# A change to a kernel

A Trainium2 kernel in raw Bass. Each change is traced through the code before it is run; then its result is given, and at the end why.

## The inputs

From the reference program:

~~~python
kernel_name = 'mk_seq_postln_d2_jaxref_r8_d6b08e'
~~~

The reference program's inputs, by name, type and shape:

~~~text
L0_attn_embedding: float32 [4, 1024, 128]
L0_attn_Wq: float32 [128, 128]
L0_attn_bq: float32 [128]
L0_attn_Wk: float32 [128, 128]
L0_attn_bk: float32 [128]
L0_attn_Wv: float32 [128, 128]
L0_attn_bv: float32 [128]
L0_attn_Wo: float32 [128, 128]
L0_attn_bo: float32 [128]
L0_ffn_wqkv: float32 [2, 128, 1536]
L0_ffn_q_scale: float32 [2, 64]
L0_ffn_k_scale: float32 [2, 64]
L0_ffn_wo: float32 [2, 512, 128]
L0_ffn_ln_g: float32 [2, 128]
L0_ffn_ln_b: float32 [2, 128]
L0_ffn_w1: float32 [2, 128, 682]
L0_ffn_b1: float32 [2, 682]
L0_ffn_w2: float32 [2, 341, 128]
L0_ffn_b2: float32 [2, 128]
L1_attn_ln_w: float32 [128]
L1_attn_ln_b: float32 [128]
L1_attn_w_q: float32 [128, 128]
L1_attn_w_kv: float32 [128, 256]
L1_attn_w_o: float32 [128, 128]
L1_attn_theta: float32 []
L1_ffn_w_gate: int32 [384, 128]
L1_ffn_w_up: int32 [384, 128]
L1_ffn_w_down: int32 [128, 384]
~~~

## The kernel

This version passes the check below. Parts that the changes do not touch are left out, as marked.

~~~python
from contextlib import ExitStack
import numpy as np
import concourse.bass as bass
from concourse import mybir
ACT = mybir.ActivationFunctionType
ALU = mybir.AluOpType
AX = mybir.AxisListType
F32 = mybir.dt.float32
BF16 = mybir.dt.bfloat16
I32 = mybir.dt.int32
P = 128
B = 4
S = 1024
D = 128
T = B * S
TILES = T // P
CH = 512
CT = CH // P
H = 16
HD = D // H
VW = 32
EPS = 1e-5
PART_PAIRS = [(0, 0), (1, 0), (2, 0), (0, 1), (1, 1), (0, 2)]
BANDS = len(PART_PAIRS) * HD
MAX_ROWS = 2
SCORE_K = BANDS + MAX_ROWS
class Step:
    def __init__(self, eng, sem, per, i, passed=None):
        self.eng, self.sem, self.per, self.i, self.n, self.passed = eng, sem, per, i, 0, passed
# ... lines 30 to 32 left out
    def wait(self):
        self.eng.wait_ge(self.sem, self.per * self.i + self.n)
# ... lines 35 to 62 left out
def pass_on(eng, passed):
    eng.sem_inc(passed, 1)
def norm_stats(nc, dve, st, stats, mv, veps, x):
    for t in range(CT):
        last = nc.vector.bn_stats(stats[:, t, :], x[:, t, :])
    st.then_wait(last)
    pass_on(dve, st.passed)
    for t in range(CT):
        last = nc.vector.bn_aggr(mv[:, t, :], stats[:, t, :])
    st.then_wait(last)
    return nc.vector.tensor_scalar(veps[:, :], mv[:, :, 1], EPS, None, ALU.add)
def phase_l0_project(nc, x, wq, bq, wk, bk, wv, bv, ident_d, q_parts, k_parts, v_all, zero_rows, zeros_d, operands):
    with ExitStack() as ctx:
        s = Scope(nc, ctx, "pj")
        ident = s.sb("ident", [P, P])
        w = {n: s.sb("w" + n, [P, D]) for n in "qkv"}
        bias = {n: s.sb("b" + n, [P, 1]) for n in "qk"}
        bqs = s.sb("bqs", [P, 1])
        bvr = s.sb("bvr", [P, D])
        X = s.sb("X", [P, 2, CT, D])
        XT = s.sb("XT", [P, 2, CH])
        F = {n: s.sb("f" + n, [P, 2, CH]) for n in "qk"}
        R = s.sb("R", [P, CH])
        PT = {n: s.sb("pt" + n, [P, 2, 3, CH], BF16) for n in "qk"}
        pT = [s.ps(f"pT{j}", [P, CH]) for j in range(2)]
        pM = {n: [s.ps(f"p{n}{j}", [P, CH]) for j in range(2)] for n in "qkv"}
        weights_in = s.sem("weights_in")
        zeroed = s.sem("zeroed")
        bias_scaled = s.sem("bias_scaled")
        cleared = s.sem("cleared")
        x_in = s.sems("x_in")
        x_turned = s.sems("x_turned")
        xt_ready = s.sems("xt_ready")
        made = {n: s.sems("made" + n) for n in "qkv"}
        taken = {n: s.sems("taken" + n) for n in "qkv"}
        split = {n: s.sems("split" + n) for n in "qk"}
        stored = {n: s.sems("stored" + n) for n in "qk"}
        dve_step = s.sem("dve_step")
        SCALE = float(HD) ** -0.5
        with nc.Block() as block:
            @block.sync
            def _(sp):
                for x_pad in zero_rows:
                    sp.dma_start(x_pad[:, 0, :], zeros_d).then_inc(zeroed, 16)
                sp.wait_ge(zeroed, 16 * len(zero_rows))
                for dst, src in ((ident[:, :], ident_d), (w["q"][:, :], wq), (w["k"][:, :], wk), (w["v"][:, :], wv),
                                 (bias["q"][:, :], column_of(bq)), (bias["k"][:, :], column_of(bk)), (bvr[:, :], row_of(bv))):
                    sp.dma_start(dst, src).then_inc(weights_in, 16)
                xr = x.rearrange("b (c t p) d -> (b c) p t d", t=CT, p=P)
                TURNS = T // CH // 2
                def load(i, j):
# ... lines 114 to 122 stand in the diff
                with sp.Fori(1, TURNS) as i:
                    for j in range(2):
                        load(i, j)
                    for j in range(2):
                        store(i - 1, j)
                for j in range(2):
                    store(TURNS - 1, j)
                for j in range(2):
                    for n in "qk":
                        sp.wait_ge(stored[n][j], 16 * TURNS)
            @block.tensor
            def _(pe):
                pe.wait_ge(weights_in, 16 * 7)
                with pe.Fori(0, T // CH // 2) as i:
                    for j in range(2):
                        pe.wait_ge(x_in[j], 16 * i + 16)
                        pe.wait_ge(xt_ready[j], i)
                        for t in range(CT):
                            last = nc.tensor.transpose(pT[j][:, t * P:(t + 1) * P], X[:, j, t, :], ident[:, :])
                        last.then_inc(x_turned[j], 1)
                    for j in range(2):
                        pe.wait_ge(xt_ready[j], i + 1)
                        for n in "qk":
                            pe.wait_ge(taken[n][j], i)
                            nc.tensor.matmul(pM[n][j][:, :], w[n][:, :], XT[:, j, :], start=True, stop=True).then_inc(made[n][j], 1)
                        pe.wait_ge(taken["v"][j], i)
                        for t in range(CT):
                            last = nc.tensor.matmul(pM["v"][j][:, t * P:(t + 1) * P], XT[:, j, t * P:(t + 1) * P], w["v"][:, :],
                                                    start=True, stop=True)
                        last.then_inc(made["v"][j], 1)
            @block.scalar
            def _(act):
                act.wait_ge(weights_in, 16 * 7)
                nc.scalar.mul(bqs[:, :], bias["q"][:, :], SCALE).then_inc(bias_scaled, 1)
                act.wait_ge(bias_scaled, 1)
                with act.Fori(0, T // CH // 2) as i:
                    for j in range(2):
                        act.wait_ge(x_turned[j], i + 1)
                        act.wait_ge(made["v"][j], i)
                        nc.scalar.copy(XT[:, j, :], pT[j][:, :]).then_inc(xt_ready[j], 1)
                    for j in range(2):
                        for n, b, scale in (("q", bqs, SCALE), ("k", bias["k"], 1.0)):
                            act.wait_ge(made[n][j], i + 1)
                            act.wait_ge(split[n][j], i)
                            act.wait_ge(stored[n][j], 16 * i)
                            nc.scalar.activation(F[n][:, j, :], pM[n][j][:, :], ACT.Identity, bias=b[:, :], scale=scale)
                            nc.scalar.activation(PT[n][:, j, 0, :], pM[n][j][:, :], ACT.Identity, bias=b[:, :], scale=scale)\
                                .then_inc(taken[n][j], 1)
            @block.vector
            def _(dve):
                dve.wait_ge(weights_in, 16 * 7)
                with dve.Fori(0, T // CH // 2) as i:
                    st = Step(dve, dve_step, 2 * 2 * 2, i)
                    for j in range(2):
                        for n in "qk":
                            dve.wait_ge(taken[n][j], i + 1)
                            dve.wait_ge(stored[n][j], 16 * i)
                            parts = PT[n][:, j]
                            st.then_wait(nc.vector.tensor_tensor(R[:, :], F[n][:, j, :], parts[:, 0, :], ALU.subtract))
                            st.then_wait(nc.vector.tensor_copy(parts[:, 1, :], R[:, :]))
                            nc.vector.tensor_tensor(parts[:, 2, :], R[:, :], parts[:, 1, :], ALU.subtract).then_inc(split[n][j], 1)
                            dve.wait_ge(split[n][j], i + 1)
                        dve.wait_ge(made["v"][j], i + 1)
                        out = v_all[:, bass.ds((2 * i + j) * CT, CT), :]
                        nc.vector.tensor_tensor(out, pM["v"][j][:, :].rearrange("p (t d) -> p t d", t=CT),
                                                bvr[:, :].rearrange("p (t d) -> p t d", t=1).broadcast_to([P, CT, D]), ALU.add)\
                            .then_inc(taken["v"][j], 1)
                    st.end()
            @block.gpsimd
            def _(pool):
                Q, K, V = operands
                for j in range(len(K)):
                    nc.gpsimd.memset(K[j][:, :, :], 1.0)
                    nc.gpsimd.memset(Q[j][:, :, :, :], 0.0)
                    nc.gpsimd.memset(V[j][:, :, :], 0.0).then_inc(cleared, 1)
                pool.wait_ge(cleared, len(K))
                for j in range(len(K)):
                    nc.gpsimd.memset(V[j][:, :, HD:HD + 1], 1.0)
def phase_l0_heads(nc, ident_d, q_parts, k_parts, v_all, attn, operands):
    UNITS = 2 * H
    NT = S // P
    HQ = S // 2
    QT = HQ // P
    ROWS = B * QT
    SLOTS = 4
    R = len(operands[0])
    with ExitStack() as ctx:
        s = Scope(nc, ctx, "hd")
        ident = s.sb("ident", [P, P])
        Q, K, V = operands
        E = [s.sb(f"E{j}", [P, B, HQ]) for j in range(SLOTS)]
        top2 = [s.sb(f"top2_{j}", [P, ROWS, 2]) for j in range(2)]
        neg = [s.sb(f"neg{j}", [P, ROWS]) for j in range(2)]
        negp = [s.sb(f"negp{j}", [ROWS, MAX_ROWS, P], BF16) for j in range(2)]
        O = s.sb("O", [P, HQ])
        inv = s.sb("inv", [P, QT, B])
        pS = [s.ps(f"pS{j}", [P, 2, HQ]) for j in range(2)]
        pX = [s.ps(f"pX{j}", [P, S // 2]) for j in range(2)]
        pO = s.ps("pO", [P, HQ])
        pT = s.ps("pT", [P, HQ])
        ident_in = s.sem("ident_in")
        loaded = s.sems("loaded", R)
        v_ready = s.sems("v_ready", R)
        scored = s.sems("scored")
        exped = s.sems("exped")
        summed = s.sems("summed", SLOTS)
        crossed = s.sems("crossed")
        topped = s.sems("topped")
        folded = s.sems("folded")
        neg_turned = s.sems("neg_turned")
        neg_high = s.sem("neg_high")
        neg_split = s.sems("neg_split")
        neg_stored = s.sems("neg_stored")
        o_ready = s.sem("o_ready")
# ... lines 237 to 243 stand in the diff
                self.n = 2 * R * i + u
                self.z = u % 2
                self.h = R * i + u // 2
                self.j = u // 2 % R
                self.round = i + u // 2 // R
                self.known = self.n if isinstance(i, int) else None
            def is_first(self):
                return self.known == 0
            def exists(self):
                return self.known is None or self.known < UNITS
        def units(eng, emit):
            def at(i, u):
                emit(Unit(i, u), Unit(i, u - 1), Unit(i, u + 1), Unit(i, u + 2))
            at(0, 0)
            turns = (UNITS - 3) // (2 * R)
            with eng.Fori(0, turns) as i:
                for u in range(1, 2 * R + 1):
                    at(i, u)
# ... lines 262 to 285 stand in the diff
                        h = R * i + j
# ... lines 287 to 293 stand in the diff
                        store_neg(0, h + 1, (h + 1) % R)
            @block.gpsimd
            def _(pool):
                for h in range(R):
                    nc.gpsimd.tensor_copy(V[h][:, :, 0:HD], v_all[:, :, h * HD:h * HD + HD]).then_inc(v_ready[h], 1)
                with pool.Fori(1, H // R) as i:
                    for j in range(R):
                        h = R * i + j
                        pool.wait_ge(summed[LAST], 2 * (NT // SLOTS) * (h - R + 1))
# ... lines 303 to 309 stand in the diff
                        pe.wait_ge(loaded[m.j], LOADS * (m.round + 1))
                    pe.wait_ge(topped[k], ROWS * m.n + q)
                    nc.tensor.matmul(pX[k][:, :], Q[m.j][:, m.z, b, t * P:(t + 1) * P],
                                     K[m.j][:, b, k * 512:(k + 1) * 512], start=True, stop=True).then_inc(crossed[k], 1)
                def turn_neg(m):
                    pe.wait_ge(folded[m.z], m.h + 1)
                    nc.tensor.transpose(pT[0:ROWS, 0:P], neg[m.z][:, :], ident[:, :]).then_inc(neg_turned[m.z], 1)
                def score(n, g, k):
                    pe.wait_ge(exped[k], NT * n.n + g)
                    for b in (2 * k, 2 * k + 1):
                        last = nc.tensor.matmul(pS[k][:, b % 2, :], K[n.j][:, b, g * P:(g + 1) * P],
                                                Q[n.j][:, n.z, b, :], start=True, stop=True)
                    last.then_inc(scored[k], 1)
                def products(n, g):
                    for k in range(2):
                        pe.wait_ge(exped[k], NT * n.n + g + 1)
                    if g == 0:
                        pe.wait_ge(o_ready, n.n)
                        pe.wait_ge(v_ready[n.j], n.round + 1)
                    for b in range(B):
                        last = nc.tensor.matmul(pO[VW * b:VW * b + VW, :], V[n.j][:, b * NT + g, :], E[g % SLOTS][:, b, :],
                                                start=(g == 0), stop=(g == NT - 1))
                    last.then_inc(summed[g % SLOTS], 1)
                def close(n):
                    pe.wait_ge(o_ready, n.n + 1)
                    for t in range(QT):
                        last = nc.tensor.transpose(pT[:, t * P:(t + 1) * P], O[:, t * P:(t + 1) * P], ident[:, :])
                    last.then_inc(o_turned, 1)
                for m in (Unit(0, 0), Unit(0, 1)):
                    for q in range(ROWS):
# ... lines 340 to 345 stand in the diff
                    for g in range(NT):
                        for k in range(2):
                            score(n, g, k)
                            if after2.exists():
                                cross(after2, 2 * g, k)
                        if g > 0:
                            products(n, g - 1)
                        elif not n.is_first():
                            products(before, NT - 1)
                        if after2.exists():
                            for k in range(2):
                                cross(after2, 2 * g + 1, k)
                        if g == 1 and after.exists():
                            if n.is_first():
                                pe.wait_ge(neg_split[0], 1)
                            else:
                                pe.wait_ge(normed, before.n)
                            turn_neg(after)
                        if g == 3 and not n.is_first():
                            if after.exists():
                                pe.wait_ge(neg_split[after.z], after.h + 1)
                            else:
                                pe.wait_ge(normed, before.n)
                            close(before)
                units(pe, unit)
                last = Unit(0, UNITS - 1)
                last.j = (H - 1) % R
                last.round = (H - 1) // R
                products(last, NT - 1)
                pe.wait_ge(normed, UNITS - 1)
# ... lines 376 to 381 stand in the diff
                    nc.scalar.copy(O[:, :], pO[:, :]).then_inc(o_ready, 1)
                def unit(n, before, after, after2):
                    for g in range(NT):
                        act.wait_ge(summed[g % SLOTS], (NT // SLOTS) * n.n + g // SLOTS)
                        for k in range(2):
                            act.wait_ge(scored[k], NT * n.n + g + 1)
                            nc.scalar.activation(E[g % SLOTS][:, 2 * k:2 * k + 2, :], pS[k][:, :, :], ACT.Exp).then_inc(exped[k], 1)
                        if g == 0 and not n.is_first():
                            take_sums(before)
                units(act, unit)
                take_sums(Unit(0, UNITS - 1))
            @block.vector
            def _(dve):
                def top(m, q):
                    if q == 0:
                        dve.wait_ge(folded[m.z], m.h)
                    for k in range(2):
                        dve.wait_ge(crossed[k], ROWS * m.n + q + 1)
                        nc.vector.tensor_reduce(top2[m.z][:, q, k:k + 1], pX[k][:, :], AX.X, ALU.max).then_inc(topped[k], 1)
                def fold(m):
                    for k in range(2):
                        dve.wait_ge(topped[k], ROWS * (m.n + 1))
                    dve.wait_ge(neg_turned[m.z], m.h)
                    nc.vector.tensor_reduce(neg[m.z][:, :], top2[m.z][:, :, :], AX.X, ALU.max, negate=True).then_inc(folded[m.z], 1)
                def split_neg(m):
                    dve.wait_ge(neg_turned[m.z], m.h + 1)
                    dve.wait_ge(neg_stored[m.z], 16 * MAX_ROWS * m.h)
                    nc.vector.tensor_copy(negp[m.z][:, 0, :], pT[0:ROWS, 0:P]).then_inc(neg_high, 1)
                    dve.wait_ge(neg_high, m.n + 1)
                    nc.vector.tensor_tensor(negp[m.z][:, 1, :], pT[0:ROWS, 0:P], negp[m.z][:, 0, :], ALU.subtract)\
                        .then_inc(neg_split[m.z], 1)
                def norm(n):
                    dve.wait_ge(o_turned, n.n + 1)
                    dve.wait_ge(normed, n.n)
                    sums = pT[:, :].rearrange("p (t b c) -> p t b c", t=QT, b=B)
                    nc.vector.reciprocal(inv[:, :, :], sums[:, :, :, HD]).then_inc(inverted, 1)
                    dve.wait_ge(inverted, n.n + 1)
                    out = attn[:, :, bass.ds(n.h * HD, HD)].rearrange("p (b z t) d -> p z t b d", b=B, z=2)[:, n.z]
                    scale = inv[:, :, :].rearrange("p t (b a) -> p t b a", a=1).broadcast_to([P, QT, B, HD])
                    nc.vector.tensor_tensor(out, sums[:, :, :, 0:HD], scale, ALU.mult).then_inc(normed, 1)
                for m in (Unit(0, 0), Unit(0, 1)):
                    for q in range(ROWS):
                        top(m, q)
                    fold(m)
                    if m.n == 0:
                        split_neg(m)
                def unit(n, before, after, after2):
                    for g in range(NT):
                        if after2.exists():
                            for q in range(g * ROWS // NT, (g + 1) * ROWS // NT):
# ... lines 432 to 440 left out
def phase_project_norm(nc, tag, attn, w_out, b_out, x_in_d, x_out_d, ident_d):
    with ExitStack() as ctx:
        s = Scope(nc, ctx, tag)
        ident = s.sb("ident", [P, P])
# ... lines 445 to 449 left out
        AT = s.sb("AT", [P, 2, CH])
# ... lines 451 to 456 left out
        pT = [s.ps(f"pT{j}", [P, CH]) for j in range(2)]
        pY = [s.ps(f"pY{j}", [P, CH]) for j in range(2)]
# ... lines 459 to 471 left out
        TURNS = T // CH // 2
        WEIGHTS = 2 + (b_out is not None)
        with nc.Block() as block:
            @block.sync
            def _(sp):
                sp.dma_start(ident[:, :], ident_d).then_inc(weights_in, 16)
# ... lines 478 to 480 left out
                rows = lambda x: x.rearrange("b (j t p) d -> b j p t d", t=CT, p=P)
                with sp.Fori(0, TURNS) as i:
                    for j in range(2):
                        sp.wait_ge(normed[j], i)
                        sp.dma_start(X[:, j], rows(x_in_d)[i, j]).then_inc(x_in[j], 16)
                    for j in range(2):
                        sp.wait_ge(normed[j], i + 1)
                        sp.dma_start(rows(x_out_d)[i, j], Z[:, j]).then_inc(stored[j], 16)
# ... lines 489 to 491 left out
            def _(pool):
                nc.gpsimd.memset(mhalf[:, :], -0.5).then_inc(mhalf_set, 1)
                pool.wait_ge(mhalf_set, 1)
                with pool.Fori(0, TURNS) as i:
                    for j in range(2):
                        pool.wait_ge(turned[j], i)
                        pass_on(pool, mhalf_set)
                        nc.gpsimd.tensor_copy(A[:, j], attn[:, bass.ds((2 * i + j) * CT, CT), :]).then_inc(staged[j], 1)
# ... lines 500 to 504 left out
            def _(pe):
                pe.wait_ge(weights_in, 16 * WEIGHTS)
                with pe.Fori(0, TURNS) as i:
                    for j in range(2):
                        pe.wait_ge(staged[j], i + 1)
                        pe.wait_ge(at_ready[j], i)
                        for t in range(CT):
                            last = nc.tensor.transpose(pT[j][:, t * P:(t + 1) * P], A[:, j, t, :], ident[:, :])
# ... lines 513 to 550 left out
WH = 8
WD = 64
# ... lines 553 to 557 left out
def phase_window_attention(nc, tag, ident_d, x_pad, w_qkv, q_scale, k_scale, w_out, tables_d, mask_d, x_out_d):
    NT = S // P
    with ExitStack() as ctx:
        s = Scope(nc, ctx, tag)
        ident = s.sb("ident", [P, P])
# ... lines 563 to 579 left out
        V = s.sb("V", [P, 2, INNER])
# ... lines 581 to 602 left out
        def reach(eng, sem, count):
            if not (isinstance(count, int) and count <= 0):
                eng.wait_ge(sem, count)
        def steps(eng, step):
            for n in range(-2, 1):
                step(n, n % 2)
            with eng.Fori(0, TILES // 2 - 2) as m:
# ... lines 610 to 615 left out
        with nc.Block() as block:
            @block.sync
            def _(sp):
                for dst, src in ((ident[:, :], ident_d), (wqkv[:, :], w_qkv), (scales[:, 0, :], row_of(q_scale)), (scales[:, 1, :], row_of(k_scale)),
                                 (tab[:, :, :, :], tables_d), (mask32[:, :, :], mask_d), (wo[:, :, :], w_out.rearrange("(a p) d -> p a d", p=P))):
                    sp.dma_start(dst, src).then_inc(weights_in, 16)
                def load_h(n, u):
                    reach(sp, turned, n - 1)
                    for half in range(2):
                        cols = slice(half * D // 2, (half + 1) * D // 2)
                        sp.dma_start(Hs[:, u, cols], x_pad[n // NT, bass.ds(n % NT * P + 1 - half, P), cols]).then_inc(h_in[u], 16)
                def load_x(n, u):
                    reach(sp, y_ready, n - 1)
                    sp.dma_start(X[:, u, :], x_pad[n // NT, bass.ds(n % NT * P + 1, P), :]).then_inc(x_in[u], 16)
# ... lines 630 to 643 left out
            def _(pe):
                pe.wait_ge(weights_in, 16 * 7)
                pe.wait_ge(cleared, 4)
                def step(n, u):
                    def turn_x():
                        pe.wait_ge(h_in[u], 32 * ((n + 2 - u) // 2 + 1))
                        reach(pe, v_ready, n + 1)
                        nc.tensor.transpose(pV[:, 0:P], Hs[:, u, :], ident[:, :]).then_inc(turned, 1)
                    if live(n):
                        pe.wait_ge(q_ready, n + 1)
                        pe.wait_ge(k_ready, n + 1)
                        for half in range(2):
# ... lines 656 to 658 left out
                            for h in range(HALF * half, HALF * half + HALF):
                                out = pS[half][:, h // 2 % 2, (h % 2) * KEYS:(h % 2 + 1) * KEYS]
                                nc.tensor.matmul(out, QT[:, h % 2, h // 2, :], KT[:, u, h // 2, :], start=True, stop=False)
                                last = nc.tensor.matmul(out, ident16[:, :], mask[:, bass.ds(n % NT, 1), :].rearrange("p a t -> p (a t)"),
# ... lines 663 to 684 left out
                    if live(n):
                        for half in range(2):
                            pe.wait_ge(scaled[half], n + 1)
                            for h in range(HALF * half, HALF * half + HALF):
                                for z in range(2):
                                    bank, c = divmod(2 * (h % HALF) + z, 4)
                                    last = nc.tensor.transpose(pS[half][:, bank, c * P:(c + 1) * P], E[:, h, z * P:(z + 1) * P], ident[:, :])
# ... lines 692 to 706 left out
                    if live(n + 1):
# ... lines 708 to 710 left out
                        for z in range(2):
                            for p in range(PAIRS):
                                last = nc.tensor.transpose(pQK[:, z, p * P:(p + 1) * P], C[:, 1 - u, z, p * P:(p + 1) * P], ident[:, :])
# ... lines 714 to 718 left out
            def _(act):
                def step(n, u):
# ... lines 721 to 751 left out
                    if live(n - 1):
                        reach(act, y_ready, n)
                        act.dma_start(x_out_d[(n - 1) // NT, bass.ds((n - 1) % NT * P, P), :], Y[:, 1 - u, :]).then_inc(stored[1 - u], 16)
                    if live(n + 1):
# ... lines 756 to 759 left out
                        for r in range(2):
                            rows = slice(WD * r, WD * r + WD)
                            last = nc.scalar.copy(QT[rows, r].rearrange("p a t -> p (a t)"), pQK[rows, 0, :])
# ... lines 763 to 794 left out
            def _(dve):
                dve.wait_ge(weights_in, 16 * 7)
                half_d = WD // 2
                for z in range(2):
# ... lines 799 to 801 left out
                    for f in range(2):
                        mine, other = slice(f * half_d, (f + 1) * half_d), slice((1 - f) * half_d, (2 - f) * half_d)
# ... lines 804 to 806 left out
                nc.vector.tensor_copy(ident16[:, :], ident[:, :]).then_inc(tab_ready, 1)
                dve.wait_ge(tab_ready, 8)
                def step(n, u):
                    if live(n):
                        for half in range(2):
                            dve.wait_ge(scored[half], n + 1)
                            reach(dve, biased[half], n)
                            sl = slice(HALF * half, HALF * half + HALF)
# ... lines 815 to 827 left out
                    if live(n):
                        for half in range(2):
                            dve.wait_ge(exped[half], n + 1)
                            reach(dve, scaled[half], n)
                            sl = slice(HALF * half, HALF * half + HALF)
# ... lines 833 to 837 left out
                    if live(n + 2):
# ... lines 839 to 842 left out
                        for z in range(2):
                            src = pQK[:, z, :].rearrange("p (h d) -> p h d", h=WH)
                            cos = C[:, u, z, :].rearrange("p (h d) -> p h d", h=WH)
                            sin = N[:, z, :].rearrange("p (h d) -> p h d", h=WH)
                            tc = tab[:, 2 * z, bass.ds(k % NT, 1), :]
                            ts = tab[:, 2 * z + 1, bass.ds(k % NT, 1), :]
                            nc.vector.tensor_tensor(cos, src, tc.broadcast_to([P, WH, WD]), ALU.mult)
                            for f in range(2):
                                mine, other = slice(f * half_d, (f + 1) * half_d), slice((1 - f) * half_d, (2 - f) * half_d)
                                last = nc.vector.tensor_tensor(sin[:, :, mine], src[:, :, other], ts[:, :, mine].broadcast_to([P, WH, half_d]),
# ... lines 853 to 868 left out
def phase_ffn(nc, tag, c, ident_d, h_pad, residuals, x_out_d, gate, norm_out, ln, hidden, weights):
# ... lines 870 to 872 left out
    CHUNKS = T // CH
    with ExitStack() as ctx:
        s = Scope(nc, ctx, tag)
        ident = s.sb("ident", [P, P])
# ... lines 877 to 882 left out
        HT = s.sb("HT", [P, 2, CH])
        G = [s.sb(f"G{k}", [P, CH]) for k in range(KT)]
        U = [s.sb(f"U{k}", [P, 2, CH]) for k in range(KT)]
# ... lines 886 to 891 left out
        pT = s.ps("pT", [P, CH])
        pG = [s.ps(f"pG{k}", [P, CH]) for k in range(KT)]
        pU = [s.ps(f"pU{k}", [P, CH]) for k in range(KT)]
        pY = s.ps("pY", [P, CH])
# ... lines 896 to 906 left out
        with nc.Block() as block:
            W = weights.place(nc, s, dict(ident=ident, wg=wg, wu=wu, wd=wd, own=own, b2r=b2r, ident_d=ident_d, ready=weights_ready,
                                          turned=weights_turned, pG=pG, width=width))
            def reach(eng, sem, count):
                if not (isinstance(count, int) and count <= 0):
                    eng.wait_ge(sem, count)
            def live(n):
                return not isinstance(n, int) or 0 <= n < CHUNKS
            def steps(eng, step):
                for n in range(-2, 1):
                    step(n, n % 2)
                with eng.Fori(0, (CHUNKS - 4) // 2) as m:
# ... lines 919 to 922 left out
            def rows(x, n):
                return x.rearrange("b (c t p) d -> b c p t d", t=CT, p=P)[n // (S // CH), n % (S // CH)]
            @block.sync
            def _(sp):
                def load_h(n, u):
                    reach(sp, turned, n - 1)
                    if ln:
                        for half in range(2):
                            cols = slice(half * D // 2, (half + 1) * D // 2)
                            sp.dma_start(Hs[:, u, :, cols], rows(h_pad[:, 1 - half:1 - half + S, cols], n)).then_inc(h_in[u], 16)
                    else:
                        sp.dma_start(Hs[:, u], rows(residuals[0], n)).then_inc(h_in[u], 16)
                def load_x(n, u):
                    reach(sp, done, n - 1)
                    for r in range(NR):
                        sp.dma_start(X[r][:, u], rows(residuals[r], n)).then_inc(x_in[u], 16)
                def store(n, u):
                    sp.wait_ge(done, n + 1)
                    sp.dma_start(rows(x_out_d, n), Z[:, u]).then_inc(stored[u], 16)
                load_h(0, 0)
                W.load(sp)
# ... lines 944 to 975 left out
            def _(pe):
                W.turn(pe)
                def step(n, u):
                    if live(n + 1):
# ... lines 980 to 984 left out
                        for t in range(CT):
                            last = nc.tensor.transpose(pT[:, t * P:(t + 1) * P], Hs[:, 1 - u, t, :], ident[:, :])
# ... lines 987 to 1024 left out
            def _(dve):
# ... lines 1026 to 1028 left out
                def step(n, u):
# ... lines 1030 to 1061 left out
                    if live(n - 1):
# ... lines 1063 to 1079 left out
                        for a, term in enumerate(adds):
# ... lines 1081 to 1097 left out
class PlainWeights:
    def __init__(self, w1, b1, w2, b2, gain, bias):
        self.src = (w1, b1, w2, b2, gain, bias)
    def place(self, nc, s, k):
# ... lines 1102 to 1104 left out
    def load(self, sp):
        k, (w1, b1, w2, b2, gain, bias) = self.k, self.src
        hidden = sum(k["width"])
        for dst, src in ((k["ident"], k["ident_d"]), (k["wg"], w1[:, hidden:2 * hidden]), (k["wu"], w1[:, 0:hidden])):
            sp.dma_start(dst[:, :], src).then_inc(k["ready"], 16)
        for t, m in enumerate(k["width"]):
            sp.dma_start(k["wd"][0:m, t, :], w2[t * P:t * P + m, :]).then_inc(k["ready"], 16)
    def load_small(self, act):
        k, (w1, b1, w2, b2, gain, bias) = self.k, self.src
# ... lines 1114 to 1116 left out
        for t, m in enumerate(k["width"]):
# ... lines 1118 to 1124 left out
class IntWeights:
    def __init__(self, w_gate, w_up, w_down):
        self.src = (w_gate, w_up, w_down)
    def place(self, nc, s, k):
# ... lines 1129 to 1135 left out
    def load(self, sp):
        k, (wg, wu, wd) = self.k, self.src
        sp.dma_start(k["ident"][:, :], k["ident_d"]).then_inc(self.raw_in, 16)
        for z, w in enumerate((wg, wu)):
            sp.dma_start(self.raw[:, z, :].rearrange("p (t d) -> p t d", d=D), w.rearrange("(t p) d -> p t d", p=P)).then_inc(self.raw_in, 16)
        sp.dma_start(self.raw[:, 2, :], wd).then_inc(self.raw_in, 16)
    def load_small(self, act):
        pass
    def prepare(self, dve):
        dve.wait_ge(self.raw_in, 16 * 4)
        self.nc.vector.tensor_copy(self.cast[:, :, :], self.raw[:, :, :]).then_inc(self.cast_done, 1)
        for z, dst in enumerate((self.k["wg"][:, :], self.k["wu"][:, :], self.k["wd"][:, :, :].rearrange("p t d -> p (t d)"))):
            dve.wait_ge(self.k["turned"], z + 1)
            self.nc.vector.tensor_copy(dst, self.k["pG"][z][:, 0:self.width]).then_inc(self.k["ready"], 1)
    def turn(self, pe):
        pe.wait_ge(self.cast_done, 1)
        for z in range(3):
            for t in range(self.width // P):
                last = self.nc.tensor.transpose(self.k["pG"][z][:, t * P:(t + 1) * P], self.cast[:, z, t * P:(t + 1) * P], self.k["ident"][:, :])
            last.then_inc(self.k["turned"], 1)
        pe.wait_ge(self.k["ready"], self.ready)
HW = HD + 1
SQ2 = HD * HD
PW = 2 * SQ2
def phase_l1_attention(nc, tag, ident_d, x_d, ln_w, ln_b, w_q, w_kv, w_o, theta, rope_d, mask1_d, mask2_d, x_out_d):
    NT = S // P
    QUARTER = HD // 2
    with ExitStack() as ctx:
        s = Scope(nc, ctx, tag)
        ident = s.sb("ident", [P, P])
# ... lines 1166 to 1176 left out
        rt = s.sb("rt", [P, 4, NT, HD])
        X = s.sb("X", [P, 2, CT, D])
        R = s.sb("R", [P, 2, CT, D])
        N = s.sb("N", [P, 2, CT, D])
        HT = s.sb("HT", [P, 2, CH])
# ... lines 1182 to 1191 left out
        QT = s.sb("QT", [P, 2, CH])
# ... lines 1193 to 1196 left out
        AT = s.sb("AT", [P, 2, CH])
# ... lines 1198 to 1203 left out
        pT = s.ps("pT", [P, CH])
        pM = [s.ps(f"pM{z}", [P, CH]) for z in range(3)]
        pF = s.ps("pF", [P, 2, CH])
        pO = s.ps("pO", [P, 2 * P])
        pZ = s.ps("pZ", [P, CH])
# ... lines 1209 to 1228 left out
        with nc.Block() as block:
            def reach(eng, sem, count):
                if not (isinstance(count, int) and count <= 0):
                    eng.wait_ge(sem, count)
            def sequences(eng, first, body):
                first()
                with eng.Fori(0, B - 1) as i:
                    body(i, True)
                body(B - 1, False)
            @block.sync
            def _(sp):
                for dst, src in ((ident[:, :], ident_d), (wqkv[:, 0:D], w_q), (wqkv[:, D:3 * D], w_kv), (wo[:, :], w_o),
# ... lines 1241 to 1243 left out
                    sp.dma_start(dst, src).then_inc(weights_in, 16)
                rows = lambda x: x.rearrange("b (j t p) d -> b j p t d", t=CT, p=P)
                def load_x(i):
                    for j in range(2):
                        reach(sp, h_normed, 2 * i)
                        sp.dma_start(X[:, j], rows(x_d)[i, j]).then_inc(x_in[j], 16)
                def body(i, more):
                    if more:
                        load_x(i + 1)
                    for j in range(2):
                        reach(sp, y_taken, 2 * i)
                        sp.dma_start(R[:, j], rows(x_d)[i, j]).then_inc(r_in[j], 16)
                    for j in range(2):
                        sp.wait_ge(done[j], i + 1)
                        sp.dma_start(rows(x_out_d)[i, j], Z[:, j]).then_inc(stored[j], 16)
                sequences(sp, lambda: load_x(0), body)
                for j in range(2):
                    sp.wait_ge(stored[j], 16 * B)
            @block.gpsimd
            def _(pool):
# ... lines 1264 to 1268 left out
                nc.gpsimd.memset(VA[:, :, :, 0:2 * HW].rearrange("p t a (r c) -> p (t a) r c", r=2)[:, :, :, HD:HW], 1.0).then_inc(set_up, 1)
                def front(i):
# ... lines 1271 to 1273 left out
                    for j in range(2):
# ... lines 1275 to 1277 left out
                        nc.gpsimd.tensor_tensor(QQ[:, j * CT:(j + 1) * CT].rearrange("p t h (a b) -> p (t h) a b", a=HD),
                                                q.rearrange("p n (d a) -> p n d a", a=1).broadcast_to([P, CT * H, HD, HD]),
                                                q.rearrange("p n (a d) -> p n a d", a=1).broadcast_to([P, CT * H, HD, HD]),
# ... lines 1281 to 1289 left out
            def _(pe):
                pe.wait_ge(weights_in, WEIGHTS)
                pe.wait_ge(set_up, 5)
                def turn_h(i, j):
# ... lines 1294 to 1296 left out
                    for t in range(CT):
                        last = nc.tensor.transpose(pT[:, t * P:(t + 1) * P], N[:, j, t, :], ident[:, :])
# ... lines 1299 to 1314 left out
                def body(i, more):
# ... lines 1316 to 1327 left out
                    for j in range(2):
# ... lines 1329 to 1334 left out
                        for t in range(CT):
                            last = nc.tensor.transpose(pT[:, t * P:(t + 1) * P], QR[:, j * CT + t, :], ident[:, :])
# ... lines 1337 to 1339 left out
                    for g in range(2):
                        last = nc.tensor.transpose(pO[:, g * P:(g + 1) * P], ZT[:, g, 0:PW], ident[:, :])
                    last.then_inc(z_turned, 1)
                    def turn_products(t):
                        if t % CT == 0:
                            pe.wait_ge(qq_ready, 2 * i + t // CT + 1)
                        for b in range(2):
                            reach(pe, ft_ready[b], NT * i + t)
                            for c in range(4):
                                last = nc.tensor.transpose(pF[:, b, c * P:(c + 1) * P],
                                                           QQ[:, t, 8 * b + 2 * c:8 * b + 2 * c + 2, :].rearrange("p h a -> p (h a)"), ident[:, :])
# ... lines 1351 to 1365 left out
                    def turn_out(t):
                        pe.wait_ge(ot_ready, NT * i + t + 1)
                        reach(pe, o_ready, NT * i + t)
                        for g in range(2):
                            last = nc.tensor.transpose(pZ[:, g * P:(g + 1) * P], OT[:, t % 2, g, :], ident[:, :])
# ... lines 1371 to 1383 left out
                    for j in range(2):
# ... lines 1385 to 1389 left out
                        for t in range(CT):
                            last = nc.tensor.transpose(pT[:, t * P:(t + 1) * P], A[:, j, t, :], ident[:, :])
# ... lines 1392 to 1401 left out
            def _(act):
# ... lines 1403 to 1410 left out
                def take_v(i, j):
                    act.wait_ge(made, 2 * i + j + 1)
                    reach(act, z_made, i)
                    v = VA[:, j * CT:(j + 1) * CT, :, 0:2 * HW].rearrange("p t a (r c) -> p (t a) r c", r=2)[:, :, :, 0:HD]
                    nc.scalar.copy(v, pM[2][:, :].rearrange("p (n r d) -> p n r d", r=2, d=HD)).then_inc(v_taken, 1)
# ... lines 1416 to 1419 left out
                def body(i, more):
# ... lines 1421 to 1427 left out
                    def take_products(t):
                        for b in range(2):
                            act.wait_ge(f_turned[b], NT * i + t + 1)
                            reach(act, o_made, NT * i + t - 1 if t >= 2 else NT * i)
                            nc.scalar.copy(FT[:, t % 2, b * CH:(b + 1) * CH], pF[:, b, :]).then_inc(ft_ready[b], 1)
# ... lines 1433 to 1452 left out
            def _(dve):
# ... lines 1454 to 1477 left out
                def take_off(kk, unit, parts):
                    for part in parts:
                        su.then_wait(nc.vector.scalar_tensor_tensor(a, kk, -part * unit, a, ALU.mult, ALU.add))
# ... lines 1481 to 1494 left out
                for z, scale in ((0, float(HD) ** -0.5), (1, 1.0)):
                    for e in range(2):
                        nc.vector.tensor_scalar(rt[:, 2 * z, :, e:HD:2], trig[:, 1], scale, None, ALU.mult)
                        last = nc.vector.tensor_scalar(rt[:, 2 * z + 1, :, e:HD:2], trig[:, 0], scale if e else -scale, None, ALU.mult)
# ... lines 1499 to 1514 left out
                def rotate(i, j):
# ... lines 1516 to 1518 left out
                    tiles = slice(j * CT, (j + 1) * CT)
                    for z in range(2):
                        src = pM[z][:, :].rearrange("p (t h d) -> p t h d", t=CT, h=H)
                        dst = Sn[:, z].rearrange("p t (h d) -> p t h d", h=H)
                        def table(k, cols, w):
                            return rt[:, k, tiles, cols].rearrange("p t (a d) -> p t a d", a=1).broadcast_to([P, CT, H, w])
                        nc.vector.tensor_tensor(C[:, z].rearrange("p t (h d) -> p t h d", h=H), src, table(2 * z, slice(0, HD), HD), ALU.mult)
                        for e in range(2):
                            last = nc.vector.tensor_tensor(dst[:, :, :, e:HD:2], src[:, :, :, 1 - e:HD:2],
                                                           table(2 * z + 1, slice(e, HD, 2), QUARTER), ALU.mult)
# ... lines 1529 to 1533 left out
                    for z, dst in ((0, QR), (1, KR)):
                        nc.vector.tensor_tensor(dst[:, tiles, :], C[:, z], Sn[:, z], ALU.add).then_inc(rotated, 1)
                def products(i, q):
# ... lines 1537 to 1539 left out
                    tiles = slice(q * n, (q + 1) * n)
                    k = KR[:, tiles, :].rearrange("p t (h d) -> p (t h) d", h=H)
                    for t in range(q * n, (q + 1) * n):
                        k = KR[:, t, :].rearrange("p (a r d) -> p a r d", r=2, d=HD)
                        for r in range(2):
                            kk = KK[:, t, :, r * SQ2:(r + 1) * SQ2].rearrange("p a (x y) -> p a x y", x=HD)
                            last = nc.vector.tensor_tensor(kk, k[:, :, r, :].rearrange("p a (d x) -> p a d x", x=1).broadcast_to([P, H // 2, HD, HD]),
                                                           k[:, :, r, :].rearrange("p a (x d) -> p a x d", x=1).broadcast_to([P, H // 2, HD, HD]),
# ... lines 1548 to 1555 left out
                def body(i, more):
# ... lines 1557 to 1560 left out
                    cols = slice(2 * (PW + 1), 2 * (PW + 1) + H * HW)
# ... lines 1562 to 1567 left out
                    for t in range(NT):
# ... lines 1569 to 1575 left out
                        nc.vector.reciprocal(r, o[:, :, :, HD]).then_inc(rec_ready, 1)
                        dve.wait_ge(rec_ready, g + 1)
                        nc.vector.tensor_tensor(A[:, t // CT, t % CT, :].rearrange("p (a r d) -> p a r d", r=2, d=HD), o[:, :, :, 0:HD],
                                                r.rearrange("p a (r x) -> p a r x", x=1).broadcast_to([P, H // 2, 2, HD]), ALU.mult)\
# ... lines 1580 to 1586 left out
                    for j in range(2):
# ... lines 1588 to 1590 left out
                        nc.vector.tensor_tensor(Y[:, j], pM[j][:, :].rearrange("p (t d) -> p t d", t=CT), R[:, j], ALU.add).then_inc(y_taken, 1)
# ... lines 1592 to 1602 left out
def build(nc, a, out):
    def scratch(name, shape, dt=F32):
        return nc.dram_tensor(name, shape, dt, kind="Internal").ap()
    q_parts = scratch("q_parts", [3, P, T], BF16)
    k_parts = scratch("k_parts", [3, P, T], BF16)
    pad = {n: scratch(n, [B, 1 + S, D]) for n in ("xa", "m0", "l0", "m1")}
    tokens = {n: v[:, 1:1 + S, :] for n, v in pad.items()}
    xb, xc = scratch("xb", [B, S, D]), scratch("xc", [B, S, D])
    with ExitStack() as ctx:
        with ExitStack() as ctx0:
# ... lines 1613 to 1616 left out
            operands = ([s0.sb(f"Q{j}", [P, 2, B, S // 2], BF16) for j in range(buffers)],
                        [s0.sb(f"K{j}", [P, B, S], BF16) for j in range(buffers)],
                        [s0.sb(f"V{j}", [P, TILES, VW]) for j in range(buffers)])
            phase_l0_project(nc, a["L0_attn_embedding"], a["L0_attn_Wq"], a["L0_attn_bq"], a["L0_attn_Wk"], a["L0_attn_bk"],
                             a["L0_attn_Wv"], a["L0_attn_bv"], a["ident"], q_parts, k_parts, v_all, list(pad.values()), a["zeros"],
                             operands)
            phase_l0_heads(nc, a["ident"], q_parts, k_parts, v_all, attn, operands)
            phase_project_norm(nc, "po", attn, a["L0_attn_Wo"], a["L0_attn_bo"], a["L0_attn_embedding"], tokens["xa"], a["ident"])
        for layer in range(2):
            x0, mid = (pad["xa"], pad["m0"]) if layer == 0 else (pad["l0"], pad["m1"])
            w = {n: a["L0_ffn_" + n][layer] for n in ("wqkv", "q_scale", "k_scale", "wo", "w1", "b1", "w2", "b2", "ln_g", "ln_b")}
            phase_window_attention(nc, f"w{layer}", a["ident"], x0, w["wqkv"], w["q_scale"], w["k_scale"], w["wo"], a["rotary"], a["mask"],
                                   mid[:, 1:1 + S, :])
            last = layer == 1
            phase_ffn(nc, f"f{layer}", 1.0, a["ident"], mid, [mid[:, 1:1 + S, :]] + ([tokens["xa"]] if last else []),
                      xb if last else tokens["l0"], ACT.Gelu, last, True, 341,
                      PlainWeights(w["w1"], w["b1"], w["w2"], w["b2"], w["ln_g"], w["ln_b"]))
        phase_l1_attention(nc, "la", a["ident"], xb, a["L1_attn_ln_w"], a["L1_attn_ln_b"], a["L1_attn_w_q"], a["L1_attn_w_kv"], a["L1_attn_w_o"],
                           a["L1_attn_theta"], a["rope"], a["mask1"], a["mask2"], xc)
        phase_ffn(nc, "f2", 1.0 / 127.0, a["ident"], None, [xc], out, ACT.Silu, True, False, 384,
                  IntWeights(a["L1_ffn_w_gate"], a["L1_ffn_w_up"], a["L1_ffn_w_down"]))
_OUTS = [((B, S, D), "float32")]
def _constants():
# ... lines 1640 to 1657 left out
    mel = np.power(f(10.0), np.linspace(f(0.0), top, HD // 2, dtype=f) / f(2595.0)) - f(1.0)
# ... lines 1659 to 1661 left out
    mask1 = np.kron(np.eye(H), np.ones((HD, HW))).reshape(P, H // 2, 2 * HW)
    mask2 = np.zeros((P, VW))
    mask2[:, 0:2 * HW] = np.kron(np.eye(2), np.full((SQ2, HW), 0.5))
    return {"ident": np.eye(P, dtype=f), "rotary": rotary, "mask": np.ascontiguousarray(mask.astype(f)), "rope": np.ascontiguousarray(rope),
            "mask1": np.ascontiguousarray(mask1.astype(f)), "mask2": mask2.astype(f), "zeros": np.zeros((B, D), f)}
# ... lines 1667 to 1680 left out
~~~

## The check

Each version is built for the chip and then run in the instruction-level simulator with its race detector on. The run must end, and the outputs must be finite and agree with the reference within bounds. A version can fail by a data race, a semaphore race, a deadlock, NaN or inf, wrong values, a read of memory that it has not written, or a refusal by the build. The simulator fills memory that was never written with NaN and refuses most reads of bytes that still belong to an earlier tile. The race detector takes semaphore waits and drains, with what follows from them, as order. Queue order serves between TensorE's matmuls and transposes, except in the row-tile case below; on another engine it does not order a compute instruction's write after an earlier compute instruction's read, whatever the distance. It also counts as data races, when nothing orders them, two engines on one PSUM bank and 32-partition quadrant, reads included; two matmuls from different row tiles of one tiling mode into one bank and quadrant; and two Pool instructions in which different Q7 cores both read or both write the same 16 partitions, the cores being counted from each operand's start partition. A wait on an engine's compute instruction covers its earlier compute instructions. Most reads of SBUF or PSUM bytes last written under another tensor's name are refused, padding included.

## Change 1, to the kernel above

~~~diff
--- before.py
+++ after.py
@@ -114,9 +114,9 @@
                     sp.wait_ge(x_turned[j], i)
                     sp.dma_start(X[:, j], xr[2 * i + j]).then_inc(x_in[j], 16)
                 def store(i, j):
-                    for n, dst in (("q", q_parts), ("k", k_parts)):
+                    for n, dst, place in (("q", q_parts, j * B + i), ("k", k_parts, 2 * i + j)):
                         sp.wait_ge(split[n][j], i + 1)
-                        sp.dma_start(dst.rearrange("a p t -> p a t")[:, :, bass.ds((2 * i + j) * CH, CH)], PT[n][:, j])\
+                        sp.dma_start(dst.rearrange("a p t -> p a t")[:, :, bass.ds(place * CH, CH)], PT[n][:, j])\
                             .then_inc(stored[n][j], 16)
                 for j in range(2):
                     load(0, j)
@@ -237,7 +237,7 @@
         o_turned = s.sem("o_turned")
         inverted = s.sem("inverted")
         normed = s.sem("normed")
-        LOADS = 16 * 3 * len(PART_PAIRS)
+        LOADS = 16 * 2 * len(PART_PAIRS)
         LAST = SLOTS - 1
         class Unit:
             def __init__(self, i, u):
@@ -262,24 +262,23 @@
             for u in range(1, UNITS - 2 * R * turns):
                 at(turns, u)
         with nc.Block() as block:
+            def load(eng, h, j, dst, src, part):
+                for band, parts in enumerate(PART_PAIRS):
+                    rows = dst[j][band * HD:band * HD + HD]
+                    flat = rows.rearrange("r z b t -> r (z b t)") if part == 0 else rows.rearrange("r b t -> r (b t)")
+                    eng.dma_start(flat, src[parts[part], bass.ds(h * HD, HD), :]).then_inc(loaded[j], 16)
             @block.sync
             def _(sp):
-                sp.dma_start(ident[:, :], ident_d).then_inc(ident_in, 16)
-                def load(h, j):
-                    for band, (a, b) in enumerate(PART_PAIRS):
-                        rows = slice(band * HD, band * HD + HD)
-                        src = q_parts[a, bass.ds(h * HD, HD), :].rearrange("r (b z t) -> r z b t", z=2, b=B)
-                        for z in range(2):
-                            sp.dma_start(Q[j][rows, z], src[:, z]).then_inc(loaded[j], 16)
-                        sp.dma_start(K[j][rows].rearrange("r b t -> r (b t)"), k_parts[b, bass.ds(h * HD, HD), :])\
-                            .then_inc(loaded[j], 16)
                 def store_neg(z, heads, j):
                     sp.wait_ge(neg_split[z], heads + 1)
                     for r in range(MAX_ROWS):
                         sp.dma_start(Q[j][BANDS + r:BANDS + r + 1, z].rearrange("r b (t p) -> r (b t) p", p=P),
                                      negp[z][:, r, :]).then_inc(neg_stored[z], 16)
-                for h in range(R):
-                    load(h, h)
+                load(sp, 0, 0, Q, q_parts, 0)
+                sp.dma_start(ident[:, :], ident_d).then_inc(ident_in, 16)
+                for h in range(1, R):
+                    load(sp, h, h, Q, q_parts, 0)
+                    load(sp, h, h, K, k_parts, 1)
                 store_neg(0, 0, 0)
                 with sp.Fori(1, H // R) as i:
                     for j in range(R):
@@ -287,7 +286,8 @@
                         store_neg(1, h - R, j)
                         store_neg(0, h - R + 1, (j + 1) % R)
                         sp.wait_ge(scored[1], 2 * NT * (h - R + 1))
-                        load(h, j)
+                        load(sp, h, j, Q, q_parts, 0)
+                        load(sp, h, j, K, k_parts, 1)
                 for h in range(H - R, H):
                     store_neg(1, h, h % R)
                     if h + 1 < H:
@@ -303,7 +303,6 @@
                         nc.gpsimd.tensor_copy(V[j][:, :, 0:HD], v_all[:, :, bass.ds(h * HD, HD)]).then_inc(v_ready[j], 1)
             @block.tensor
             def _(pe):
-                pe.wait_ge(ident_in, 16)
                 def cross(m, q, k):
                     b, t = divmod(q, QT)
                     if m.z == 0 and q == 0 and k == 0:
@@ -340,6 +339,7 @@
                         for k in range(2):
                             cross(m, q, k)
                     if m.n == 0:
+                        pe.wait_ge(ident_in, 16)
                         turn_neg(m)
                 def unit(n, before, after, after2):
                     pe.wait_ge(neg_stored[n.z], 16 * MAX_ROWS * (n.h + 1))
@@ -376,6 +376,7 @@
                 close(last)
             @block.scalar
             def _(act):
+                load(act, 0, 0, K, k_parts, 1)
                 def take_sums(n):
                     act.wait_ge(summed[LAST], (NT // SLOTS) * (n.n + 1))
                     act.wait_ge(o_turned, n.n)
~~~

### Trace

**Step 1. The hunks.**
1. `store` in phase_l0_project: the DRAM column block of `q_parts` becomes `j * B + i`; `k_parts` keeps `2 * i + j`.
2. `LOADS` goes from 16·3·6 = 288 to 16·2·6 = 192, the count on `loaded[j]`.
3. A shared `load` moves to block level: one DMA per band and operand into `Q[j]` or `K[j]`. The `z` split of Q disappears. Sync issues head 0's Q, then `ident`, then heads 1 to R-1.
4. The loop's `load(h, j)` becomes two calls.
5. The PE's first `pe.wait_ge(ident_in, 16)` is removed.
6. The same wait is added before the first `turn_neg`.
7. The scalar engine issues head 0's K loads.

**Step 2. Does the new q_parts layout cover every block once?** T = 4096 and CH = 512, so `TURNS` = 4 and there are 8 blocks. Chunk c = 2i + j holds batch c // 2 = i and half c % 2 = j, because S = 1024 is two chunks. Within the loop `store(i - 1, j)` runs with i = 1, 2, 3: indices 0, 1, 2 give places 0, 1, 2 for j = 0 and 4, 5, 6 for j = 1. The tail `store(TURNS - 1, j)` gives 3 and 7. All of 0..7 are written once, and block z·4 + b holds half z of batch b. The last column is 7·512 + 512 = 4096, within bounds. The expression puts an integer before the loop value; the printed code elsewhere puts the loop value first after a product such as `2 * i`. Ordinary integer arithmetic is meant, and no printed line shows it refused.

**Step 3. Does the reader use that same order?** Q is `[P, 2, B, S // 2]`. `rows.rearrange("r z b t -> r (z b t)")` is [8, 4096], with offset z·2048 + b·512 + t. The source `src[parts[0], bass.ds(h * HD, HD), :]` is [8, 4096] with offset (z·4 + b)·512 + t. These are equal. For z = 1, b = 2, t = 5 both give 3077, and the store wrote that block at j = 1, i = 2: place 6, 6·512 + 5 = 3077. The old reader took `(b z t)`, so writer and reader changed together. K is `[P, B, S]`, flattened `(b t)`, and its source still has blocks in order 2b + half: unchanged. `parts[part]` takes element 0 of the pair for Q and 1 for K, as `(a, b)` did. No other printed reader of `q_parts` exists, and `x_out` paths use `attn`, whose indexing is untouched.

**Step 4. Are the DMA operands legal?** Partition rows are band·8 to band·8 + 8, at most 48, in dim 0; the later dim is a contiguous run of 4096 bf16 elements inside one tensor row (2·4·512 = 4096). No dtype cast occurs, both being BF16. The Trainium skill's DMA page has DMAs issued from SP and ACT both as HWDGE, plain copies included, so `act` may issue this. Descriptor counts are tiny against 65,535.

**Step 5. Does the count on `loaded[j]` match?** Each head issues 6 Q and 6 K DMAs, each adding 16: 192. Head 0 gets 96 from sync and 96 from scalar; each head from 1 to R-1 gets 192 from sync. In the loop, `load(sp, h, j, Q, ...)` and `load(sp, h, j, K, ...)` add 192 again. PE waits `LOADS * (m.round + 1)`: 192 for round 0, 384 for round 1. No head is loaded twice or missed: K for 0 comes only from `load(act, 0, 0, K, k_parts, 1)`, outside any loop.

**Step 6. Can the wait at 192 be met by different increments, since two queues feed `loaded[0]`?** The warning on the DMA page is that two DMAs sharing one semaphore make intermediate values ambiguous. Here 192 is the sum of everything issued to `loaded[0]` in round 0, so every one of the twelve has landed. Round 1 increments come only after `sp.wait_ge(scored[1], 2 * NT * (h - R + 1))`; for h = R that is 16, which needs units 0 and 1 scored, and PE passed the 192 wait earlier. At a later trip h the same chain links each reload to head h - R. The question is settled by that `scored[1]` wait.

**Step 7. Does a reload overwrite operands still in use?** For head h - R both units make 8 increments each on `scored[1]`, and the last is g = 7, k = 1 of the second unit. Its cross matmuls, which read the same Q and K, were issued earlier on PE, as were the k = 0 scores. The TensorE page says matmuls start and complete in program order, and a wait covers earlier ones. The Q DMA now spans both z, yet both units are covered by the count. `store_neg` writes partitions 48 and 49 only, so it does not meet rows 0..47.

**Step 8. What orders scalar's K[0] DMA after its predecessors?** Two things precede it in the other phase: the Pool memset `nc.gpsimd.memset(K[j][:, :, :], 1.0)` and the sync stores into `k_parts`. Pool ends that phase waiting on `cleared`, after the K memsets, and sync ends waiting on `stored[n][j]` ≥ 16·TURNS. The boundary is the end of the `nc.Block()`. The printed heads phase leans on that boundary across engines: Pool reads `v_all`, written by VectorE, with no wait, and sync writes Q, which Pool cleared. The scalar queue had its own block in both phases and so meets the same boundary. The K tensor keeps its name, so rows 48 upward still hold 1.0 from the memset, and rows 0..47 are written before PE reads them past `loaded[0]`.

**Step 9. Does the moved ident wait leave a transpose uncovered?** The PE sequence is 16 rows × 2 crosses of unit 0 (`ROWS` = 4·4 = 16), none using `ident`; then `pe.wait_ge(ident_in, 16)`, then `turn_neg`. Later `turn_neg` and `close` transposes follow on the same queue. No other printed engine in this phase reads `ident`.

**Step 10. Can the new order stall?** Scalar issues six DMAs without a wait and goes on to its units. Sync reaches `store_neg(0, 0, 0)` only after issuing every load and `ident`. PE needs `loaded[0]` (sync and scalar, both unconditional), then `topped`, then `folded[0]` and `ident_in`; VectorE then splits and sync stores. When R is 1 the range 1..R-1 is empty and head 0 is still complete. No cycle appears.

**Step 11. Weighing.** No fault was found. The riskiest new access is scalar's DMA into `K[0]`, on a semaphore shared with sync. On the reading side `pe.wait_ge(loaded[m.j], LOADS * (m.round + 1))` closes it, at a full sum of 192; on the writing side the end of the earlier block does, after its `stored` and `cleared` waits. The remaining doubt is the layout permutation, which matches block by block. The forecast is that the version should pass.

Verdict before the run: it passes the check (chance of passing: 94 in 100).

### Result

The version passed the check.

## Why change 1 passed

A near version deadlocked:

~~~text
DeadlockException: Deadlock detected!
simulate(): machine quiescent with 19 timeline(s) still parked — deadlock:
  core 0 I-13910: parked on SemWait { wait: SyncWait { sync_type: semaphore, id: 116, ant_name: Some("hd_summed3"), wait_mode: sem_ge_reg, wait_value: None, wait_reg: Some("Pool_tmp_617") }, receive_overhead_ns: 8 }
  core 0 I-3902: parked on SemWait { wait: SyncWait { sync_type: semaphore, id: 109, ant_name: Some("hd_scored0"), wait_mode: sem_ge_imm, wait_value: Some(1), wait_reg: None }, receive_overhead_ns: 8 }
[cut]
~~~

From that version to this one:

~~~diff
--- before.py
+++ after.py
@@ -276,4 +276,5 @@
                                      negp[z][:, r, :]).then_inc(neg_stored[z], 16)
                 load(sp, 0, 0, Q, q_parts, 0)
+                sp.dma_start(ident[:, :], ident_d).then_inc(ident_in, 16)
                 for h in range(1, R):
                     load(sp, h, h, Q, q_parts, 0)
@@ -303,5 +304,4 @@
             @block.tensor
             def _(pe):
-                pe.wait_ge(ident_in, 16)
                 def cross(m, q, k):
                     b, t = divmod(q, QT)
@@ -340,4 +340,5 @@
                             cross(m, q, k)
                     if m.n == 0:
+                        pe.wait_ge(ident_in, 16)
                         turn_neg(m)
                 def unit(n, before, after, after2):
~~~

The easiest break was the identity load. Change 1 deletes the old first line of sync's part, `sp.dma_start(ident[:, :], ident_d).then_inc(ident_in, 16)`, and puts the same DMA back after `load(sp, 0, 0, Q, q_parts, 0)`. That line gives `ident_in` its only printed increments, 16, and the PE's `pe.wait_ge(ident_in, 16)` needs exactly 16.

The near version lacks the DMA but keeps the wait at the head of the PE's part, so the PE issues no matmul in that part. The two printed parks fit. `hd_scored0` with value 1 is scalar's first `act.wait_ge(scored[k], NT * n.n + g + 1)`. `hd_summed3` is Pool's `pool.wait_ge(summed[LAST], ...)`. The PE increments both semaphores. Its own park on `ident_in` is likely among the cut lines.

The rule comes from the code: a wait needs an increment that some queue issues without depending on it. Here sync issues the DMA before any wait of its part. The wait may stand later because the 32 crosses of unit 0 do not read `ident`; the first `turn_neg` does.

The other risks also close. Each head adds 6 · 2 · 16 = 192 to `loaded[j]`, as `LOADS` says, and the `j * B + i` blocks are read back in `(z b t)` order.

On a chip. No chip run of this version is shown, and a pass in the simulator leaves that open.

The trace in hindsight. The forecast was right. Steps 9 and 10 decided it for the identity: the first transpose comes after the moved wait, and sync issues `ident` before `store_neg`. Steps 2, 3 and 5 closed the layout and the count; 8 blocks, offset 3077 and 192 recount correctly.

Step 8 has one false detail: "Pool ends that phase waiting on `cleared`". After that wait Pool still issues `nc.gpsimd.memset(V[j][:, :, HD:HD + 1], 1.0)`. The K memsets do precede the wait, so the closure for K stands.

The result settles two doubts: step 2's integer-first index `j * B + i` builds, and step 8's block boundary orders scalar's K DMA for the checker. No step rested on a guess about left-out lines.

To carry over. When loads are reordered or shared between queues and a wait moves with them, check that the DMA behind each remaining wait is still issued, with the full count, ahead of anything that depends on that wait. Check too that the moved wait still precedes the first reader.
